# Write-back of edge gates to DRAM in the overflow passes: load the earlier gates, add them on GpSimd and store from the sync queue

A Trainium2 kernel in raw Bass, reviewed for correctness before it was run.

## The reference

~~~python
import numpy as np
import jax
import jax.numpy as jnp
def _softmax(x, axis=-1):
    return jax.nn.softmax(x, axis=axis)
def _gelu(x):
    return jax.nn.gelu(x, approximate=True)
def _silu(x):
    return jax.nn.silu(x)
def _sigmoid(x):
    return jax.nn.sigmoid(x)
def _layernorm(x, axis=-1, eps=1e-5):
    m = jnp.mean(x, axis=axis, keepdims=True)
    v = jnp.var(x, axis=axis, keepdims=True)
    return (x - m) / jnp.sqrt(v + eps)
def _scatter_add(tgt, idx, src, axis=0):
    return tgt.at[idx].add(src)
def _segment_sum(src, seg, n):
    return jax.ops.segment_sum(src, seg, n)
kernel_name = 'mk_adj_seq_d1_adj_256_0780d2'
def setup_inputs(seed: int = 0):
    np.random.seed(seed)
    _w = jnp.asarray
    def _rec_inputs():
        import jax
        import jax.numpy as jnp
        _gk = jax.random.key(seed)
        x = -9.806e-05 + 1 * jax.random.normal(jax.random.fold_in(_gk, 1), (16, 1024, 256), jnp.float32)
        _a = jax.random.bernoulli(jax.random.fold_in(_gk, 2), 0.03125, (1024, 1024))
        _a = jnp.logical_or(_a, jnp.swapaxes(_a, -1, -2))
        _a = jnp.logical_or(_a, jnp.eye(1024, dtype=bool))
        _af = _a.astype(jnp.float32)
        _af = _af * jax.random.uniform(jax.random.fold_in(_gk, 3), (1024, 1024), jnp.float32, 0.05, 0.189921)
        adj = _af
        return x, adj
    x, adj = _rec_inputs()
    def _L0_gnn_setup():
        import jax, jax.numpy as jnp
        import numpy as np
        B, C, D = (16, 128, 256)
        key = jax.random.key(seed)
        ks = jax.random.split(key, 12)
        s = 0.05
        return {'h_t': jax.random.normal(ks[0], (B, C, D), jnp.float32), 'A_a': jax.random.normal(ks[1], (C, C), jnp.float32) * s, 'A_m': jax.random.normal(ks[2], (C, C), jnp.float32) * s, 'W1': jax.random.normal(ks[3], (2 * D, D), jnp.float32) * s, 'b1': jax.random.normal(ks[4], (D,), jnp.float32) * s, 'W2': jax.random.normal(ks[5], (D, 1), jnp.float32) * s, 'b2': jax.random.normal(ks[6], (1,), jnp.float32) * s, 'Wa': jax.random.normal(ks[7], (D, D), jnp.float32) * s, 'ba': jax.random.normal(ks[8], (D,), jnp.float32) * s, 'Wm': jax.random.normal(ks[9], (D, D), jnp.float32) * s, 'bm': jax.random.normal(ks[10], (D,), jnp.float32) * s, 'beta1': jnp.float32(1.0), 'beta2': jnp.float32(1.0), 'beta3': jnp.float32(1.0)}
    _L0_gnn_all = _L0_gnn_setup()
    _L0_gnn_in = {k: v for k, v in _L0_gnn_all.items() if k in ('W1', 'b1', 'W2', 'b2', 'Wa', 'ba', 'Wm', 'bm', 'beta1', 'beta2', 'beta3', )}
    del _L0_gnn_all
    return {
        "x": x,
        "adj": adj,
        "L0_gnn_W1": _L0_gnn_in["W1"],
        "L0_gnn_b1": _L0_gnn_in["b1"],
        "L0_gnn_W2": _L0_gnn_in["W2"],
        "L0_gnn_b2": _L0_gnn_in["b2"],
        "L0_gnn_Wa": _L0_gnn_in["Wa"],
        "L0_gnn_ba": _L0_gnn_in["ba"],
        "L0_gnn_Wm": _L0_gnn_in["Wm"],
        "L0_gnn_bm": _L0_gnn_in["bm"],
        "L0_gnn_beta1": _L0_gnn_in["beta1"],
        "L0_gnn_beta2": _L0_gnn_in["beta2"],
        "L0_gnn_beta3": _L0_gnn_in["beta3"],
    }
def reference(x, adj, L0_gnn_W1, L0_gnn_b1, L0_gnn_W2, L0_gnn_b2, L0_gnn_Wa, L0_gnn_ba, L0_gnn_Wm, L0_gnn_bm, L0_gnn_beta1, L0_gnn_beta2, L0_gnn_beta3):
    import jax
    import jax.numpy as jnp
    def _L0_gnn_ref(h_t, A_a, A_m, W1, b1, W2, b2, Wa, ba, Wm, bm, beta1, beta2, beta3):
        import jax, jax.numpy as jnp
        import numpy as np
        B, C, D = (16, 128, 256)
        d = h_t.shape[-1]
        pre_u = jnp.einsum('bud,dk->buk', h_t, W1[:d])
        pre_v = jnp.einsum('bvd,dk->bvk', h_t, W1[d:])
        hidden = jax.nn.relu(pre_u[:, :, None, :] + pre_v[:, None, :, :] + b1)
        S = jax.nn.sigmoid(jnp.einsum('buvk,ko->buvo', hidden, W2)[..., 0] + b2[0])
        a_t = jnp.einsum('buv,bud->bvd', S * A_a, h_t)
        m_t = jnp.einsum('uv,bud->bvd', A_m, h_t) * h_t
        z_t = beta1 * h_t + beta2 * (jnp.einsum('bvd,de->bve', a_t, Wa) + ba) + beta3 * (jnp.einsum('bvd,de->bve', m_t, Wm) + bm)
        return z_t
    x = _L0_gnn_ref(x, adj, adj, L0_gnn_W1, L0_gnn_b1, L0_gnn_W2, L0_gnn_b2, L0_gnn_Wa, L0_gnn_ba, L0_gnn_Wm, L0_gnn_bm, L0_gnn_beta1, L0_gnn_beta2, L0_gnn_beta3)
    return x
_drawn_inputs = setup_inputs
def setup_inputs(seed=0):
    import zlib
    import numpy as np
    out = dict(_drawn_inputs(seed))
    spreads = {}
    factors = {'L0_gnn_b1': 8.0}
    for name, (base, spread) in spreads.items():
        noise = np.random.default_rng([zlib.crc32(name.encode()), seed]).standard_normal(out[name].shape)
        drawn = base * np.exp(spread * noise) if base else spread * noise
        out[name] = jnp.asarray(drawn.astype(out[name].dtype))
    for name, factor in factors.items():
        out[name] = (out[name] * factor).astype(out[name].dtype)
    return out
~~~

## The kernel before

This version passed the check below.

~~~python
import concourse.bass as bass
from concourse import mybir
from contextlib import ExitStack
def gnn_edges_kernel(nc, x, adj, W1, b1, W2, b2, Wa, ba, Wm, bm, beta1, beta2, beta3, out):
    fp32 = mybir.dt.float32
    fp32r = mybir.dt.float32r
    i32 = mybir.dt.int32
    ALU = mybir.AluOpType
    ACT = mybir.ActivationFunctionType
    AX = mybir.AxisListType.X
    B, N, D = x.shape
    P = 128
    NT, DT = N // P, D // P
    BANK = 512
    UB, VB = 96, 32
    ST = -(-N // UB)
    NB = N // VB
    NU = ST * UB
    TILES = 2
    SLOTS = TILES * P
    PASSES = UB * VB // SLOTS
    BD = B * D
    PARTS = 2
    CH = BD // BANK
    UNITS = CH * TILES
    RING = 4
    BPC = BANK // D
    JUNK = 8
    u_rows = nc.dram_tensor("u_rows", (NU, PARTS, B, D), fp32, kind="Internal").ap()
    v_rows = nc.dram_tensor("v_rows", (N, PARTS, B, D), fp32, kind="Internal").ap()
    hWa_dram = nc.dram_tensor("hWa_dram", (B, N, D), fp32, kind="Internal").ap()
    base_dram = nc.dram_tensor("base_dram", (B, N, D), fp32, kind="Internal").ap()
    gate_dram = nc.dram_tensor("gate_dram", (B, NU, N), fp32, kind="Internal").ap()
    ctx = ExitStack()
    with ctx:
        def sb(name, shape, dt=fp32, scope=ctx):
            return scope.enter_context(nc.sbuf_tensor(name, shape, dt))
        def pb(name, shape, scope=ctx):
            return scope.enter_context(nc.psum_tensor(name, shape, fp32))
        def sem(name):
            return ctx.enter_context(nc.semaphore(name))
        def finish_step(sems):
            nc.all_engine_barrier()
            for s in sems:
                nc.sync.sem_clear(s)
            nc.all_engine_barrier()
        ident = sb("ident", [P, P])
        ones = sb("ones", [1, P])
        betas = sb("betas", [P, 4])
        w2_row = sb("w2_row", [P, D])
        loaded = sem("loaded")
        zeroed = sem("zeroed")
        setup = sem("setup")
        ident_step = sem("ident_step")
        with ExitStack() as phase:
            W1_sb = sb("W1_sb", [P, DT, 2, D], scope=phase)
            Wa_sb = sb("Wa_sb", [P, DT, D], scope=phase)
            Wm_sb = sb("Wm_sb", [P, DT, D], scope=phase)
            b1_row = sb("b1_row", [1, D], scope=phase)
            bias_row = sb("bias_row", [P, 2, D], scope=phase)
            adj_sb = sb("adj_sb", [P, NT, N], scope=phase)
            h = sb("h", [P, NT, D], scope=phase)
            hT = sb("hT", [P, DT, N], scope=phase)
            mT = sb("mT", [P, DT, N], scope=phase)
            base = sb("base", [P, NT, D], scope=phase)
            hWa = sb("hWa", [P, NT, D], scope=phase)
            split = sb("split", [P, NT, PARTS, 2, D], fp32r, scope=phase)
            zero = sb("zero", [NU - N, PARTS * BD], scope=phase)
            wide = pb("wide", [P, 4 * BANK], scope=phase)
            pairs = [pb(f"pair{i}", [P, BANK], scope=phase) for i in range(4)]
            with nc.Block() as block:
                @block.sync
                def _(sp):
                    n = 0
                    for dst, src in ((W1_sb[:, :, 0, :], W1[0:D, :].rearrange("(c p) k -> p c k", p=P)),
                                     (W1_sb[:, :, 1, :], W1[D:2 * D, :].rearrange("(c p) k -> p c k", p=P)),
                                     (Wa_sb[:], Wa.rearrange("(c p) k -> p c k", p=P)),
                                     (Wm_sb[:], Wm.rearrange("(c p) k -> p c k", p=P)),
                                     (b1_row[:], b1.rearrange("(a k) -> a k", a=1)),
                                     (w2_row[:], W2.rearrange("k a -> a k").broadcast_to([P, D])),
                                     (bias_row[:, 0, :], ba.rearrange("(a k) -> a k", a=1).broadcast_to([P, D])),
                                     (bias_row[:, 1, :], bm.rearrange("(a k) -> a k", a=1).broadcast_to([P, D])),
                                     (betas[:, 0:1], beta1.rearrange("(a k) -> a k", a=1).broadcast_to([P, 1])),
                                     (betas[:, 1:2], beta2.rearrange("(a k) -> a k", a=1).broadcast_to([P, 1])),
                                     (betas[:, 2:3], beta3.rearrange("(a k) -> a k", a=1).broadcast_to([P, 1])),
                                     (betas[:, 3:4], b2.rearrange("(a k) -> a k", a=1).broadcast_to([P, 1])),
                                     (adj_sb[:], adj.rearrange("(t p) v -> p t v", p=P))):
                        sp.dma_start(dst, src).then_inc(loaded, 16)
                        n += 16
                    sp.wait_ge(zeroed, 2)
                    sp.dma_start(u_rows[N:NU, :, :, :].rearrange("n q b k -> n (q b k)"),
                                 zero[:]).then_inc(loaded, 16)
                    sp.wait_ge(loaded, n + 16)
                @block.vector
                def _(dve):
                    nc.vector.memset(ones[:], 1.0).then_inc(zeroed, 1)
                    nc.vector.memset(zero[:], 0.0).then_inc(zeroed, 1)
                    dve.wait_ge(loaded, 14 * 16)
                    nc.vector.tensor_scalar(Wa_sb[:], Wa_sb[:], betas[:, 1:2], None, ALU.mult).then_inc(setup, 1)
                    nc.vector.tensor_scalar(Wm_sb[:], Wm_sb[:], betas[:, 2:3], None, ALU.mult).then_inc(setup, 1)
                    nc.vector.tensor_scalar(bias_row[:, 0, :], bias_row[:, 0, :], betas[:, 1:2], None,
                                            ALU.mult).then_inc(setup, 1)
                    dve.wait_ge(setup, 3)
                    nc.vector.scalar_tensor_tensor(out=bias_row[:, 0, :], in0=bias_row[:, 1, :], scalar=betas[:, 2:3],
                                                   in1=bias_row[:, 0, :], op0=ALU.mult, op1=ALU.add).then_inc(setup, 1)
                    dve.wait_ge(setup, 4)
                @block.gpsimd
                def _(pool):
                    nc.gpsimd.memset(ident[:], 0.0).then_inc(ident_step, 1)
                    pool.wait_ge(ident_step, 1)
                    nc.gpsimd.affine_select(out=ident[:], in_=ident[:], compare_op=ALU.not_equal, fill=1.0, base=0,
                                            pattern=[[-1, P]], channel_multiplier=1).then_inc(ident_step, 1)
                    pool.wait_ge(ident_step, 2)
            h_loaded = sem("h_loaded")
            hT_psum = sem("hT_psum")
            hT_ready = sem("hT_ready")
            pre_psum = sem("pre_psum")
            high_ready = sem("high_ready")
            split_ready = sem("split_ready")
            hWa_psum = sem("hWa_psum")
            hWa_ready = sem("hWa_ready")
            msg_psum = sem("msg_psum")
            msg_ready = sem("msg_ready")
            scaled = sem("scaled")
            base_psum = sem("base_psum")
            base_ready = sem("base_ready")
            stored = sem("stored")
            node_sems = [h_loaded, hT_psum, hT_ready, pre_psum, high_ready, split_ready, hWa_psum, hWa_ready,
                         msg_psum, msg_ready, scaled, base_psum, base_ready, stored]
            with nc.Fori(0, B) as b:
                with nc.Block() as block:
                    @block.sync
                    def _(sp):
                        sp.dma_start(h[:], x[b, :, :].rearrange("(t p) d -> p t d", p=P)).then_inc(h_loaded, 16)
                        sp.wait_ge(split_ready, NT)
                        for w, rows in ((0, u_rows), (1, v_rows)):
                            for q in range(PARTS):
                                sp.dma_start(rows[0:N, q, b, :].rearrange("(t p) k -> p t k", p=P),
                                             split[:, :, q, w, :].bitcast(fp32)).then_inc(stored, 16)
                        sp.wait_ge(hWa_ready, NT // 2)
                        sp.dma_start(hWa_dram[b, :, :].rearrange("(t p) d -> p t d", p=P), hWa[:]).then_inc(stored, 16)
                        sp.wait_ge(base_ready, NT // 2)
                        sp.dma_start(base_dram[b, :, :].rearrange("(t p) d -> p t d", p=P), base[:]).then_inc(stored, 16)
                        sp.wait_ge(stored, (2 * PARTS + 2) * 16)
                    @block.tensor
                    def _(pe):
                        pe.wait_ge(h_loaded, 16)
                        for c in range(DT):
                            for t in range(NT):
                                last = nc.tensor.transpose(wide[:, c * N + t * P:c * N + (t + 1) * P],
                                                           h[:, t, c * P:(c + 1) * P], ident[:])
                            last.then_inc(hT_psum, 1)
                        pe.wait_ge(hT_ready, DT)
                        for t in range(NT):
                            if t >= 4:
                                pe.wait_ge(split_ready, t - 3)
                            bank = pairs[t % 4]
                            for c in range(DT):
                                nc.tensor.matmul(bank[:], hT[:, c, t * P:(t + 1) * P],
                                                 W1_sb[:, c, :, :].rearrange("p w k -> p (w k)"),
                                                 start=(c == 0), stop=False)
                            nc.tensor.matmul(bank[:, D:2 * D], ones[0:1, :], b1_row[0:1, :],
                                             start=False, stop=True).then_inc(pre_psum, 1)
                        for c in range(DT):
                            for n in range(N // BANK):
                                for t in range(NT):
                                    last = nc.tensor.matmul(wide[:, c * N + n * BANK:c * N + (n + 1) * BANK],
                                                            h[:, t, c * P:(c + 1) * P],
                                                            adj_sb[:, t, n * BANK:(n + 1) * BANK],
                                                            start=(t == 0), stop=(t == NT - 1))
                        last.then_inc(msg_psum, 1)
                        for t in range(NT):
                            if t % 2 == 0:
                                pe.wait_ge(split_ready, NT // 2 + t // 2 + 1)
                            for c in range(DT):
                                last = nc.tensor.matmul(pairs[t // 2][:, (t % 2) * D:(t % 2 + 1) * D],
                                                        hT[:, c, t * P:(t + 1) * P], Wa_sb[:, c, :],
                                                        start=(c == 0), stop=(c == DT - 1))
                            if t % 2:
                                last.then_inc(hWa_psum, 1)
                        pe.wait_ge(msg_ready, DT)
                        for t in range(NT):
                            if t % 2 == 0:
                                pe.wait_ge(hWa_ready, t // 2 + 1)
                            for c in range(DT):
                                last = nc.tensor.matmul(pairs[t // 2][:, (t % 2) * D:(t % 2 + 1) * D],
                                                        mT[:, c, t * P:(t + 1) * P], Wm_sb[:, c, :],
                                                        start=(c == 0), stop=(c == DT - 1))
                            if t % 2:
                                last.then_inc(base_psum, 1)
                    @block.scalar
                    def _(act):
                        act.wait_ge(hT_psum, 1)
                        nc.scalar.copy(hT[:, 0, :], wide[:, 0:N]).then_inc(hT_ready, 1)
                        for t in range(NT):
                            act.wait_ge(pre_psum, t + 1)
                            nc.scalar.copy(split[:, t, 0, :, :].rearrange("p w k -> p (w k)"),
                                           pairs[t % 4][:]).then_inc(high_ready, 1)
                        for t in range(NT // 2):
                            act.wait_ge(hWa_psum, t + 1)
                            nc.scalar.copy(hWa[:, 2 * t:2 * t + 2, :].rearrange("p t k -> p (t k)"),
                                           pairs[t][:]).then_inc(hWa_ready, 1)
                    @block.vector
                    def _(dve):
                        dve.wait_ge(hT_psum, 2)
                        nc.vector.tensor_copy(hT[:, 1, :], wide[:, N:2 * N]).then_inc(hT_ready, 1)
                        for t in range(NT):
                            dve.wait_ge(high_ready, t + 1)
                            nc.vector.tensor_tensor(split[:, t, 1, :, :].rearrange("p w k -> p (w k)"), pairs[t % 4][:],
                                                    split[:, t, 0, :, :].rearrange("p w k -> p (w k)").bitcast(fp32),
                                                    ALU.subtract).then_inc(split_ready, 1)
                        dve.wait_ge(msg_psum, 1)
                        for c in range(DT):
                            nc.vector.tensor_tensor(mT[:, c, :], wide[:, c * N:(c + 1) * N], hT[:, c, :],
                                                    ALU.mult).then_inc(msg_ready, 1)
                        dve.wait_ge(scaled, 2)
                        for t in range(NT // 2):
                            dve.wait_ge(base_psum, t + 1)
                            rows = base[:, 2 * t:2 * t + 2, :].rearrange("p t k -> p (t k)")
                            nc.vector.tensor_tensor(rows, rows, pairs[t][:], ALU.add).then_inc(base_ready, 1)
                    @block.gpsimd
                    def _(pool):
                        pool.wait_ge(h_loaded, 16)
                        nc.gpsimd.tensor_scalar(base[:], h[:], betas[:, 0:1], None, ALU.mult).then_inc(scaled, 1)
                        pool.wait_ge(scaled, 1)
                        nc.gpsimd.tensor_tensor(base[:], base[:],
                                                bias_row[:, 0, :].rearrange("p (a k) -> p a k", a=1).broadcast_to([P, NT, D]),
                                                ALU.add).then_inc(scaled, 1)
                finish_step(node_sems)
        edges = ctx.enter_context(ExitStack())
        adj_u = sb("adj_u", [UB, ST, N], scope=edges)
        rank_end = sb("rank_end", [UB, ST * N + VB], scope=edges)
        row_start = sb("row_start", [UB, ST * NB + 1], scope=edges)
        row_end = sb("row_end", [UB, ST * NB + 1], scope=edges)
        slot_row = sb("slot_row", [UB, SLOTS], scope=edges)
        slot_col = sb("slot_col", [P, TILES, VB], scope=edges)
        passes_i = sb("passes_i", [1, 1], i32, scope=edges)
        with ExitStack() as phase:
            is_edge = sb("is_edge", [UB, ST * N], scope=phase)
            restart = sb("restart", [UB, N], scope=phase)
            above = sb("above", [UB, UB], scope=phase)
            counts = sb("counts", [UB, ST * NB], scope=phase)
            ones_col = sb("ones_col", [UB, 1], scope=phase)
            full = sb("full", [1, 4], scope=phase)
            levels = sb("levels", [1, PASSES], scope=phase)
            over = sb("over", [1, PASSES], scope=phase)
            start_psum = pb("start_psum", [UB, BANK], scope=phase)
            total_psum = pb("total_psum", [1, BANK], scope=phase)
            a_loaded = sem("a_loaded")
            a_zero = sem("a_zero")
            consts = sem("consts")
            step = sem("step")
            counted = sem("counted")
            summed = sem("summed")
            with nc.Block() as block:
                @block.sync
                def _(sp):
                    whole = N // UB
                    sp.dma_start(adj_u[:, 0:whole, :],
                                 adj[0:whole * UB, :].rearrange("(s p) v -> p s v", p=UB)).then_inc(a_loaded, 16)
                    sp.wait_ge(a_zero, 1)
                    sp.dma_start(adj_u[0:N - whole * UB, whole, :], adj[whole * UB:N, :]).then_inc(a_loaded, 16)
                    sp.wait_ge(a_loaded, 32)
                @block.gpsimd
                def _(pool):
                    nc.gpsimd.memset(above[:], 0.0).then_inc(consts, 1)
                    pool.wait_ge(consts, 1)
                    nc.gpsimd.affine_select(out=above[:], in_=above[:], compare_op=ALU.is_ge, fill=1.0, base=0,
                                            pattern=[[-1, UB]], channel_multiplier=1).then_inc(consts, 1)
                    nc.gpsimd.iota(slot_row[:], pattern=[[1, SLOTS]], base=0, channel_multiplier=0,
                                   allow_small_or_imprecise_dtypes=True).then_inc(consts, 1)
                    nc.gpsimd.iota(slot_col[:], pattern=[[P, TILES], [0, VB]], base=1, channel_multiplier=1,
                                   allow_small_or_imprecise_dtypes=True).then_inc(consts, 1)
                    nc.gpsimd.iota(levels[:], pattern=[[SLOTS, PASSES]], base=0, channel_multiplier=0,
                                   allow_small_or_imprecise_dtypes=True).then_inc(consts, 1)
                @block.vector
                def _(dve):
                    done = [0]
                    def link(ins):
                        done[0] += 1
                        ins.then_inc(step, 1)
                        dve.wait_ge(step, done[0])
                    nc.vector.memset(adj_u[:, ST - 1, :], 0.0).then_inc(a_zero, 1)
                    link(nc.vector.memset(restart[:], 1.0))
                    link(nc.vector.memset(restart[:].rearrange("p (n w) -> p n w", w=VB)[:, :, 0:1], 0.0))
                    link(nc.vector.memset(ones_col[:], 1.0))
                    link(nc.vector.memset(rank_end[:, ST * N:], 0.0))
                    link(nc.vector.memset(row_start[:, ST * NB:], 0.0))
                    link(nc.vector.memset(row_end[:, ST * NB:], 0.0))
                    dve.wait_ge(a_loaded, 32)
                    link(nc.vector.tensor_scalar(is_edge[:], adj_u[:].rearrange("p s v -> p (s v)"), 0.0, None, ALU.not_equal))
                    for s in range(ST):
                        link(nc.vector.tensor_tensor_scan(rank_end[:, s * N:(s + 1) * N], restart[:],
                                                          is_edge[:, s * N:(s + 1) * N], 0.0, ALU.mult, ALU.add))
                    link(nc.vector.tensor_copy(counts[:], rank_end[:, 0:ST * N].rearrange("p (n w) -> p n w", w=VB)[:, :, VB - 1]))
                    nc.vector.memset(full[:], 0.0).then_inc(counted, 1)
                    link(nc.vector.tensor_tensor(rank_end[:, 0:ST * N], rank_end[:, 0:ST * N], is_edge[:], ALU.mult))
                    dve.wait_ge(summed, 1)
                    link(nc.vector.tensor_copy(row_start[:, 0:ST * NB], start_psum[:, 0:ST * NB]))
                    link(nc.vector.tensor_tensor(row_end[:, 0:ST * NB], row_start[:, 0:ST * NB], counts[:], ALU.add))
                    blocks = rank_end[:, 0:ST * N].rearrange("p (n w) -> p n w", w=VB)
                    link(nc.vector.tensor_tensor(blocks, blocks,
                                                 row_start[:, 0:ST * NB].rearrange("p (n a) -> p n a", a=1).broadcast_to([UB, ST * NB, VB]),
                                                 ALU.add))
                    link(nc.vector.tensor_reduce(full[:, 0:1], total_psum[0:1, 0:ST * NB], AX, ALU.max))
                    dve.wait_ge(consts, 5)
                    link(nc.vector.tensor_scalar(over[:], levels[:], full[:, 0:1], None, ALU.is_lt))
                    link(nc.vector.tensor_reduce(full[:, 1:2], over[:], AX, ALU.add))
                    link(nc.vector.tensor_copy(passes_i[:], full[:, 1:2]))
                @block.tensor
                def _(pe):
                    pe.wait_ge(counted, 1)
                    pe.wait_ge(consts, 2)
                    nc.tensor.matmul(start_psum[:, 0:ST * NB], above[:], counts[:], start=True, stop=True)
                    nc.tensor.matmul(total_psum[0:1, 0:ST * NB], ones_col[:], counts[:], start=True, stop=True).then_inc(summed, 1)
        passes = nc.values_load(passes_i[0:1, 0:1], min_val=0, max_val=PASSES)
        rows = [sb(f"rows{i}", [P, PARTS, BD], fp32r, scope=edges) for i in range(2)]
        pick = [sb(f"pick{i}", [P, SLOTS], fp32r, scope=edges) for i in range(2)]
        ge_start = sb("ge_start", [UB, SLOTS], scope=edges)
        u_of_slot = [sb(f"u_of_slot{i}", [P, TILES, UB], scope=edges) for i in range(2)]
        v_of_slot = [sb(f"v_of_slot{i}", [P, TILES, VB], scope=edges) for i in range(2)]
        junk = sb("junk", [P, JUNK, D], scope=edges)
        score = [sb(f"score{i}", [P, TILES, B], scope=edges) for i in range(2)]
        gate = [sb(f"gate{i}", [P, TILES, B], scope=edges) for i in range(2)]
        spread = [sb(f"spread{i}", [P, TILES, B, VB], scope=edges) for i in range(2)]
        placed = [sb(f"placed{i}", [UB, B, VB], scope=edges) for i in range(2)]
        gated = sb("gated", [UB, B, 2 * VB], scope=edges)
        with ExitStack() as phase:
            gather = [pb(f"gather{i}", [P, BANK], scope=phase) for i in range(RING)]
            rank_psum = pb("rank_psum", [P, BANK], scope=phase)
            flip_psum = pb("flip_psum", [P, BANK], scope=phase)
            place_psum = [pb(f"place_psum{i}", [UB, BANK], scope=phase) for i in range(2)]
            rows_loaded = [sem("rows_loaded0"), sem("rows_loaded1")]
            pick_u_part = sem("pick_u_part")
            pick_u = sem("pick_u")
            ranked = sem("ranked")
            v_picked = sem("v_picked")
            flipped = sem("flipped")
            picks_ready = sem("picks_ready")
            gathered = sem("gathered")
            scored = sem("scored")
            gated_slots = sem("gated_slots")
            spread_ready = sem("spread_ready")
            placed_psum = sem("placed_psum")
            placed_ready = sem("placed_ready")
            masked = sem("masked")
            gate_stored = sem("gate_stored")
            edge_sems = [*rows_loaded, pick_u_part, pick_u, ranked, v_picked, flipped, picks_ready, gathered, scored,
                         gated_slots, spread_ready, placed_psum, placed_ready, masked, gate_stored]
            def strip(s, first):
                with nc.Block() as block:
                    def waits(eng, sem_, value):
                        if not isinstance(value, int) or value > 0:
                            eng.wait_ge(sem_, value)
                    def load_v(sp, n, par):
                        for q in range(PARTS):
                            sp.dma_start(rows[par][UB:P, q, :].bitcast(fp32),
                                         v_rows[bass.ds(n * VB, VB), q, :, :].rearrange("n b k -> n (b k)")).then_inc(rows_loaded[par], 16)
                    def store(sp, j):
                        dst = gate_dram[:, bass.ds(s * UB, UB), bass.ds(j * 2 * VB, 2 * VB)].rearrange("b u v -> u b v")
                        if first:
                            sp.dma_start(dst, gated[:]).then_inc(gate_stored, 16)
                        else:
                            sp.dma_start(dst, gated[:], accum_op=ALU.add).then_inc(gate_stored, 16)
                    @block.sync
                    def _(sp):
                        for par in range(2):
                            for q in range(PARTS):
                                sp.dma_start(rows[par][0:UB, q, :].bitcast(fp32),
                                             u_rows[bass.ds(s * UB, UB), q, :, :].rearrange("n b k -> n (b k)")).then_inc(rows_loaded[par], 16)
                            load_v(sp, par, par)
                        for par in range(2):
                            sp.wait_ge(gathered, UNITS * (par + 1))
                            load_v(sp, par + 2, par)
                        with sp.Fori(1, NB // 2 - 1) as j:
                            for par in range(2):
                                sp.wait_ge(gathered, j * (2 * UNITS) + UNITS * (par + 1))
                                load_v(sp, j * 2 + (2 + par), par)
                                if par == 0 and first:
                                    sp.wait_ge(masked, j * 2)
                                    store(sp, j - 1)
                        if first:
                            for j in (NB // 2 - 2, NB // 2 - 1):
                                sp.wait_ge(masked, 2 * (j + 1))
                                store(sp, j)
                            sp.wait_ge(gate_stored, 16 * (NB // 2))
                    @block.tensor
                    def _(pe):
                        def rank(n, par):
                            waits(pe, pick_u, n + 1)
                            waits(pe, v_picked, n)
                            for t in range(TILES):
                                last = nc.tensor.matmul(rank_psum[:, t * VB:(t + 1) * VB],
                                                        pick[par][0:UB, t * P:(t + 1) * P].bitcast(fp32),
                                                        rank_end[:, bass.ds(s * N + n * VB, VB)], start=True, stop=True)
                            last.then_inc(ranked, 1)
                        def flip(n, par):
                            waits(pe, v_picked, n + 1)
                            waits(pe, picks_ready, 2 * n)
                            for t in range(TILES):
                                nc.tensor.transpose(flip_psum[:, t * UB:(t + 1) * UB],
                                                    pick[par][0:UB, t * P:(t + 1) * P].bitcast(fp32), ident[0:UB, 0:UB])
                            for t in range(TILES):
                                last = nc.tensor.matmul(flip_psum[UB:P, 2 * UB + t * P:2 * UB + (t + 1) * P],
                                                        v_of_slot[par][:, t, :], ident[:], start=True, stop=True)
                            last.then_inc(flipped, 1)
                        def place(n, par):
                            waits(pe, spread_ready, TILES * (n + 1))
                            waits(pe, placed_ready, n - 1 if isinstance(n, int) else n + (-1))
                            for t in range(TILES):
                                last = nc.tensor.matmul(place_psum[par][:], u_of_slot[par][:, t, :],
                                                        spread[par][:, t, :, :].rearrange("p b v -> p (b v)"),
                                                        start=(t == 0), stop=(t == TILES - 1))
                            last.then_inc(placed_psum, 1)
                        def one(n, j, par, prev, prev_n):
                            waits(pe, rows_loaded[par], 16 * PARTS * (j + 2))
                            waits(pe, picks_ready, 2 * (n + 1))
                            for c in range(CH):
                                for t in range(TILES):
                                    unit = c * TILES + t
                                    if unit == 6:
                                        rank(n + 1, 1 - par)
                                    if unit == 10 and prev:
                                        place(prev_n, 1 - par)
                                    if unit == 13:
                                        flip(n + 1, 1 - par)
                                    if not isinstance(n, int) or n * UNITS + unit >= RING:
                                        waits(pe, scored, n * UNITS + (unit - RING + 1))
                                    for q in range(PARTS):
                                        last = nc.tensor.matmul(gather[unit % RING][:], pick[par][:, t * P:(t + 1) * P],
                                                                rows[par][:, q, c * BANK:(c + 1) * BANK],
                                                                start=(q == 0), stop=(q == PARTS - 1))
                                    last.then_inc(gathered, 1)
                        rank(0, 0)
                        flip(0, 0)
                        one(0, 0, 0, False, 0)
                        one(1, 0, 1, True, 0)
                        with pe.Fori(1, NB // 2) as j:
                            one(j * 2, j, 0, True, j * 2 + (-1))
                            one(j * 2 + 1, j, 1, True, j * 2)
                        place(NB - 1, 1)
                    @block.vector
                    def _(dve):
                        def pick_rows(n, par):
                            col = s * NB + n
                            waits(dve, gathered, n * UNITS + (-UNITS))
                            nc.vector.tensor_scalar(ge_start[:], slot_row[:], row_start[:, bass.ds(col, 1)], None,
                                                    ALU.is_ge).then_inc(pick_u_part, 1)
                            waits(dve, pick_u_part, n + 1)
                            nc.vector.scalar_tensor_tensor(out=pick[par][0:UB, :], in0=slot_row[:],
                                                           scalar=row_end[:, bass.ds(col, 1)], in1=ge_start[:],
                                                           op0=ALU.is_lt, op1=ALU.mult).then_inc(pick_u, 1)
                        def pick_columns(n, par):
                            waits(dve, ranked, n + 1)
                            waits(dve, spread_ready, n * TILES + (-TILES))
                            nc.vector.tensor_tensor(v_of_slot[par][:], rank_psum[:, 0:TILES * VB].rearrange("p (t v) -> p t v", t=TILES),
                                                    slot_col[:], ALU.is_equal).then_inc(v_picked, 1)
                        def one(n, par):
                            pick_rows(n + 1, 1 - par)
                            waits(dve, gated_slots, n + (-1))
                            for c in range(CH):
                                for t in range(TILES):
                                    unit = c * TILES + t
                                    waits(dve, gathered, n * UNITS + (unit + 1))
                                    for i in range(BPC):
                                        b_ = c * BPC + i
                                        slot = (unit * BPC + i) % JUNK
                                        if i == 0 and unit % 2 == 0:
                                            waits(dve, scored, n * UNITS + (unit - 2))
                                        ins = nc.vector.scalar_tensor_tensor(
                                            out=junk[:, slot, :], in0=gather[unit % RING][:, i * D:(i + 1) * D], scalar=0.0,
                                            in1=w2_row[:], op0=ALU.max, op1=ALU.mult, accum_out=score[par][:, t, b_:b_ + 1])
                                    ins.then_inc(scored, 1)
                                    if unit == 10:
                                        pick_columns(n + 1, 1 - par)
                        pick_rows(0, 0)
                        pick_columns(0, 0)
                        one(0, 0)
                        one(1, 1)
                        with dve.Fori(1, NB // 2) as j:
                            one(j * 2, 0)
                            one(j * 2 + 1, 1)
                    @block.scalar
                    def _(act):
                        def sigmoid(n, par):
                            waits(act, scored, (n + 1) * UNITS)
                            waits(act, spread_ready, n * TILES + (-TILES))
                            nc.scalar.activation(gate[par][:], score[par][:], ACT.Sigmoid, bias=betas[:, 3:4]).then_inc(gated_slots, 1)
                        def take_placed(n, par):
                            waits(act, placed_psum, n + 1)
                            waits(act, masked, n + (-1))
                            nc.scalar.copy(placed[par][:].rearrange("p b v -> p (b v)"), place_psum[par][:]).then_inc(placed_ready, 1)
                        def take_picks(n, par):
                            waits(act, flipped, n + 1)
                            waits(act, placed_psum, n + (-1))
                            nc.scalar.copy(u_of_slot[par][:].rearrange("p t u -> p (t u)"), flip_psum[:, 0:TILES * UB]).then_inc(picks_ready, 1)
                            nc.scalar.copy(pick[par][UB:P, :], flip_psum[UB:P, 2 * UB:2 * UB + SLOTS]).then_inc(picks_ready, 1)
                        def one(n, par, prev, prev_n):
                            if prev:
                                sigmoid(prev_n, 1 - par)
                                take_placed(prev_n, 1 - par)
                            take_picks(n + 1, 1 - par)
                        take_picks(0, 0)
                        one(0, 0, False, 0)
                        one(1, 1, True, 0)
                        with act.Fori(1, NB // 2) as j:
                            one(j * 2, 0, True, j * 2 + (-1))
                            one(j * 2 + 1, 1, True, j * 2)
                        sigmoid(NB - 1, 1)
                        take_placed(NB - 1, 1)
                    @block.gpsimd
                    def _(pool):
                        def spread_gates(n, par):
                            waits(pool, gated_slots, n + 1)
                            waits(pool, placed_psum, n + (-1))
                            for t in range(TILES):
                                nc.gpsimd.tensor_tensor(
                                    spread[par][:, t, :, :],
                                    v_of_slot[par][:, t, :].rearrange("p (a v) -> p a v", a=1).broadcast_to([P, B, VB]),
                                    gate[par][:, t, :].rearrange("p (b a) -> p b a", a=1).broadcast_to([P, B, VB]),
                                    ALU.mult).then_inc(spread_ready, 1)
                        def mask(n, j, par):
                            waits(pool, placed_ready, n + 1)
                            if par == 0:
                                waits(pool, gate_stored, 16 * j)
                            nc.gpsimd.tensor_tensor(
                                gated[:, :, par * VB:(par + 1) * VB], placed[par][:],
                                adj_u[:].rearrange("p s v -> p (s v)")[:, bass.ds(s * N + n * VB, VB)]
                                .rearrange("p (a v) -> p a v", a=1).broadcast_to([UB, B, VB]),
                                ALU.mult).then_inc(masked, 1)
                            if par == 1 and not first:
                                waits(pool, masked, n + 1)
                                store(pool, j)
                        spread_gates(0, 0)
                        mask(0, 0, 0)
                        with pool.Fori(1, NB // 2) as j:
                            spread_gates(j * 2 + (-1), 1)
                            mask(j * 2 + (-1), j - 1, 1)
                            spread_gates(j * 2, 0)
                            mask(j * 2, j, 0)
                        spread_gates(NB - 1, 1)
                        mask(NB - 1, NB // 2 - 1, 1)
                        if not first:
                            pool.wait_ge(gate_stored, 16 * (NB // 2))
                finish_step(edge_sems)
            with nc.Fori(0, ST) as s:
                strip(s, True)
            shifted = sem("shifted")
            with nc.If(passes > 1):
                with nc.Fori(1, passes):
                    with nc.Block() as block:
                        @block.vector
                        def _(dve):
                            nc.vector.tensor_scalar(slot_row[:], slot_row[:], float(SLOTS), None, ALU.add).then_inc(shifted, 1)
                            nc.vector.tensor_scalar(slot_col[:], slot_col[:], float(SLOTS), None, ALU.add).then_inc(shifted, 1)
                            dve.wait_ge(shifted, 2)
                    finish_step([shifted])
                    with nc.Fori(0, ST) as s:
                        strip(s, False)
                    finish_step([shifted])
        edges.close()
        with ExitStack() as phase:
            gate_b = sb("gate_b", [P, NT, N], scope=phase)
            hWa_b = sb("hWa_b", [P, NT, D], scope=phase)
            z = sb("z", [P, NT, D], scope=phase)
            z_psum = [pb(f"z_psum{i}", [P, BANK], scope=phase) for i in range(4)]
            gate_loaded = [sem(f"gate_loaded{i}") for i in range(NT)]
            hWa_loaded = sem("hWa_loaded")
            z_loaded = sem("z_loaded")
            z_summed = sem("z_summed")
            z_ready = sem("z_ready")
            z_stored = sem("z_stored")
            with nc.Fori(0, B) as b:
                with nc.Block() as block:
                    @block.sync
                    def _(sp):
                        sp.dma_start(hWa_b[:], hWa_dram[b, :, :].rearrange("(t p) d -> p t d", p=P)).then_inc(hWa_loaded, 16)
                        for t in range(NT):
                            sp.dma_start(gate_b[:, t, :], gate_dram[b, t * P:(t + 1) * P, :]).then_inc(gate_loaded[t], 16)
                        sp.dma_start(z[:], base_dram[b, :, :].rearrange("(t p) d -> p t d", p=P)).then_inc(z_loaded, 16)
                        sp.wait_ge(z_ready, NT // 2)
                        sp.dma_start(out[b, :, :].rearrange("(t p) d -> p t d", p=P), z[:]).then_inc(z_stored, 16)
                        sp.wait_ge(z_stored, 16)
                    @block.tensor
                    def _(pe):
                        pe.wait_ge(hWa_loaded, 16)
                        for v in range(NT):
                            for t in range(NT):
                                pe.wait_ge(gate_loaded[t], 16)
                                last = nc.tensor.matmul(z_psum[v // 2][:, (v % 2) * D:(v % 2 + 1) * D],
                                                        gate_b[:, t, v * P:(v + 1) * P], hWa_b[:, t, :],
                                                        start=(t == 0), stop=(t == NT - 1))
                            if v % 2:
                                last.then_inc(z_summed, 1)
                    @block.vector
                    def _(dve):
                        dve.wait_ge(z_loaded, 16)
                        for t in range(NT // 2):
                            dve.wait_ge(z_summed, t + 1)
                            rows_ = z[:, 2 * t:2 * t + 2, :].rearrange("p t k -> p (t k)")
                            nc.vector.tensor_tensor(rows_, rows_, z_psum[t][:], ALU.add).then_inc(z_ready, 1)
                finish_step([*gate_loaded, hWa_loaded, z_loaded, z_summed, z_ready, z_stored])
_INS = ['x', 'adj', 'L0_gnn_W1', 'L0_gnn_b1', 'L0_gnn_W2', 'L0_gnn_b2', 'L0_gnn_Wa', 'L0_gnn_ba', 'L0_gnn_Wm',
        'L0_gnn_bm', 'L0_gnn_beta1', 'L0_gnn_beta2', 'L0_gnn_beta3']
_OUTS = [((16, 1024, 256), 'float32')]
def kernel(**inputs):
    import numpy as _np
    import concourse.bacc as _bacc
    from concourse import mybir as _mybir
    from concourse.bass_utils import run_bass_kernel_spmd as _run
    nc = _bacc.Bacc("TRN2", target_bir_lowering=False, num_devices=1)
    arrays, args = {}, []
    for name in _INS:
        a = _np.asarray(inputs[name])
        a = _np.ascontiguousarray(a.reshape(1) if a.ndim == 0 else a)
        arrays[f"in_{name}_dram"] = a
        args.append(nc.dram_tensor(f"in_{name}_dram", a.shape, _mybir.dt.from_np(a.dtype), kind="ExternalInput").ap())
    for i, (shape, dtype) in enumerate(_OUTS):
        dt = _mybir.dt.from_np(_np.dtype(dtype))
        args.append(nc.dram_tensor(f"out_{i}_dram", shape, dt, kind="ExternalOutput").ap())
    gnn_edges_kernel(nc, *args)
    r = _run(nc, [arrays], core_ids=[0])
    got = tuple(r.results[0][f"out_{i}_dram"] for i in range(len(_OUTS)))
    return got[0]
~~~

## The change

Blocks with more than 256 edges need extra passes, and each extra pass must add its gates to those already in `gate_dram`. The change replaces the accumulating DMA issued from GpSimd with an explicit read, add and write. The sync engine loads the earlier block pair into a new buffer `earlier`, GpSimd adds it into `gated`, and the sync engine stores the sum. First and later passes now share one store path on the sync queue, with two new semaphores for the handshake.

~~~diff
--- before.py
+++ after.py
@@ -324,8 +324,9 @@
         gate = [sb(f"gate{i}", [P, TILES, B], scope=edges) for i in range(2)]
         spread = [sb(f"spread{i}", [P, TILES, B, VB], scope=edges) for i in range(2)]
         placed = [sb(f"placed{i}", [UB, B, VB], scope=edges) for i in range(2)]
         gated = sb("gated", [UB, B, 2 * VB], scope=edges)
+        earlier = sb("earlier", [UB, B, 2 * VB], scope=edges)
         with ExitStack() as phase:
             gather = [pb(f"gather{i}", [P, BANK], scope=phase) for i in range(RING)]
             rank_psum = pb("rank_psum", [P, BANK], scope=phase)
             flip_psum = pb("flip_psum", [P, BANK], scope=phase)
@@ -344,10 +345,13 @@
             placed_psum = sem("placed_psum")
             placed_ready = sem("placed_ready")
             masked = sem("masked")
             gate_stored = sem("gate_stored")
+            earlier_loaded = sem("earlier_loaded")
+            merged = sem("merged")
             edge_sems = [*rows_loaded, pick_u_part, pick_u, ranked, v_picked, flipped, picks_ready, gathered, scored,
-                         gated_slots, spread_ready, placed_psum, placed_ready, masked, gate_stored]
+                         gated_slots, spread_ready, placed_psum, placed_ready, masked, gate_stored,
+                         earlier_loaded, merged]
             def strip(s, first):
                 with nc.Block() as block:
                     def waits(eng, sem_, value):
                         if not isinstance(value, int) or value > 0:
@@ -356,13 +360,14 @@
                         for q in range(PARTS):
                             sp.dma_start(rows[par][UB:P, q, :].bitcast(fp32),
                                          v_rows[bass.ds(n * VB, VB), q, :, :].rearrange("n b k -> n (b k)")).then_inc(rows_loaded[par], 16)
                     def store(sp, j):
-                        dst = gate_dram[:, bass.ds(s * UB, UB), bass.ds(j * 2 * VB, 2 * VB)].rearrange("b u v -> u b v")
-                        if first:
-                            sp.dma_start(dst, gated[:]).then_inc(gate_stored, 16)
-                        else:
-                            sp.dma_start(dst, gated[:], accum_op=ALU.add).then_inc(gate_stored, 16)
+                        place_ = gate_dram[:, bass.ds(s * UB, UB), bass.ds(j * 2 * VB, 2 * VB)].rearrange("b u v -> u b v")
+                        waits(sp, masked, (j + 1) * 2)
+                        if not first:
+                            sp.dma_start(earlier[:], place_).then_inc(earlier_loaded, 16)
+                            waits(sp, merged, j + 1)
+                        sp.dma_start(place_, gated[:]).then_inc(gate_stored, 16)
                     @block.sync
                     def _(sp):
                         for par in range(2):
                             for q in range(PARTS):
@@ -375,16 +380,13 @@
                         with sp.Fori(1, NB // 2 - 1) as j:
                             for par in range(2):
                                 sp.wait_ge(gathered, j * (2 * UNITS) + UNITS * (par + 1))
                                 load_v(sp, j * 2 + (2 + par), par)
-                                if par == 0 and first:
-                                    sp.wait_ge(masked, j * 2)
+                                if par == 0:
                                     store(sp, j - 1)
-                        if first:
-                            for j in (NB // 2 - 2, NB // 2 - 1):
-                                sp.wait_ge(masked, 2 * (j + 1))
-                                store(sp, j)
-                            sp.wait_ge(gate_stored, 16 * (NB // 2))
+                        for j in (NB // 2 - 2, NB // 2 - 1):
+                            store(sp, j)
+                        sp.wait_ge(gate_stored, 16 * (NB // 2))
                     @block.tensor
                     def _(pe):
                         def rank(n, par):
                             waits(pe, pick_u, n + 1)
@@ -529,9 +531,10 @@
                                 .rearrange("p (a v) -> p a v", a=1).broadcast_to([UB, B, VB]),
                                 ALU.mult).then_inc(masked, 1)
                             if par == 1 and not first:
                                 waits(pool, masked, n + 1)
-                                store(pool, j)
+                                waits(pool, earlier_loaded, 16 * (j + 1))
+                                nc.gpsimd.tensor_tensor(gated[:], gated[:], earlier[:], ALU.add).then_inc(merged, 1)
                         spread_gates(0, 0)
                         mask(0, 0, 0)
                         with pool.Fori(1, NB // 2) as j:
                             spread_gates(j * 2 + (-1), 1)
@@ -539,10 +542,8 @@
                             spread_gates(j * 2, 0)
                             mask(j * 2, j, 0)
                         spread_gates(NB - 1, 1)
                         mask(NB - 1, NB // 2 - 1, 1)
-                        if not first:
-                            pool.wait_ge(gate_stored, 16 * (NB // 2))
                 finish_step(edge_sems)
             with nc.Fori(0, ST) as s:
                 strip(s, True)
             shifted = sem("shifted")
~~~

## The check

The check is the build for the chip, then a run in the instruction-level simulator with its race detector on. The run must end, and the outputs must be finite and agree with the reference within bounds. The ways it can end:

A. it passes
B. a data race: two accesses to the same memory (SBUF, PSUM or DRAM) that nothing orders, a PSUM bank conflict among them
C. a semaphore race: a wait that different increments can meet, or an increment or clear that is not ordered with a wait and can change what the wait sees
D. deadlock or hang: instructions wait on each other for ever, whether the build finds the cycle, the simulator stops, or the run times out
E. NaN or inf turns up in an output or on the way
F. wrong values: finite, but they differ from the reference by more than the check allows
G. a read of memory that was never written or still holds another tile's data, or an access out of bounds
H. the build refuses the kernel: no space, an operand or instruction that the hardware rules do not allow, or a check of the builder such as low-precision accumulation
I. the chip stops the program with an error

## The review, before the run

Constants: NB = 32, so there are 16 stores per strip. UB = 96, ST = 11, NU = 1056, PASSES = 12.

**Handshake in later passes (highest risk).** For pair j, SP waits `masked` >= 2(j+1), issues the load into `earlier`, and waits `merged` >= j+1. Pool, in `mask(2j+1, j, 1)`, raises `masked` to 2j+2 before it waits `earlier_loaded` >= 16(j+1). The load therefore never depends on the merge, and no cycle forms. After the add, `merged` becomes j+1 and SP stores.

**SP blocked while PE needs rows.** In trip j at par 0, SP has seen `gathered` = (2j+1)·16 and issued `load_v(2j+2)`. It then waits `masked` >= 2j. That needs `place(2j-1)`, which PE runs at unit 10 of `one(2j)`, already finished. Rows for block 2j+1 were requested in the previous trip. Pool reaches `mask(2j-1)` after `mask(2j-2, j-1, 0)`, which needs `gate_stored` 16(j-1), the store of the trip before. Nothing waits on a later SP instruction.

**Trip counts.** The loop runs j = 1..14 and stores 0..13; the tail stores 14 and 15. The last waits are `masked` 32, `merged` 16, `earlier_loaded` 256 and `gate_stored` 256. Pool merges once in each of the 15 loop trips and once after, which makes 16. The first-pass waits equal the old ones: store(j-1) gives (j-1+1)·2 = 2j.

**`earlier`.** Load j+1 overwrites it only after SP has waited `merged` >= j+1, so Pool's read is finished. Across strips, the barriers of `finish_step` order it. The load fills all [96, 16, 64] elements.

**`gated`.** The wait `waits(pool, masked, n + 1)` covers both half-writes before the in-place add, across the Q7 cores too. The store follows `merged`. The next pair's first write waits `gate_stored` 16(j+1), and its par 1 write comes later on Pool.

**`gate_dram`.** The load of place j finishes before its store through `earlier_loaded`, Pool and `merged`. Store j and load j+1 touch different columns. The first pass writes all 1056 rows and 1024 columns, so no unwritten byte is read. Padding rows hold zero because `adj_u` is zeroed there. SP's closing `gate_stored` wait is now unconditional, so removing Pool's is safe.

**Semaphore races.** At most one store and one load are in flight. Store j+1 needs `masked` 2j+4, behind Pool's wait for store j, and each load is confirmed through `merged` before the next. Both new semaphores are in `edge_sems`. Every increment is waited for before the barrier and clear. They stay at zero in first-pass strips.

**Build.** `earlier` adds 4096 B per partition. The main edge buffers are `adj_u` 45056, `rank_end` 45184, `rows` 65536, `junk` 8192 and `spread` 8192. With the rest, the sum is about 196,250 B, below the roughly 208 KiB that the Trainium skill's SBUF page gives as usable. No PSUM is added. The symbolic forms `j - 1`, `16 * (...)` and `(n + 1) * UNITS` were already in use. The load has the same access pattern as the existing dynamic store, and no cast or accumulate remains, so the sync queue is legal. The Pool add is fp32, SBUF only, with equal shapes.

**Numerics.** A later pass gives zero outside its slots, so the sum equals the old accumulate. With edge density about 0.0615, an ordinary block holds about 189 edges and a diagonal one about 219 with deviation about 15. Often `passes` is 1 and the new path only has to build; if it runs, the trace above holds.

Least trusted: the `masked` / `earlier_loaded` / `merged` exchange in `store` and `mask`, since SP now stalls there between row loads. The numbers close it.

Chances: A 93%, B 2%, C 1%, D 1%, E 0.3%, F 0.7%, G 0.5%, H 1.3%, I 0.2%.

Forecast: A.

## The result

The version passed the check.

## Which parts matter

Each of these was run through the same check:

- the change without its part at lines 360 to 364 (from `dst = gate_dram[:, bass.ds(s * UB, UB), bass.ds(j * 2 * VB, 2 * VB)].r`) of the kernel before: was refused by the build ("ValueError: only gpsimd (software DGE) can do dma accum on TRN2, not the sync queue /   line 559, in gnn_edges_kernel: strip(s, False) /   line 369, in strip: @block.sync")
- the change without its part at lines 379 to 386 (from `if par == 0 and first:`) of the kernel before: passed the check

## Why

The two reduced runs divide the change into what the check executed and what it only built.

**The later passes were built but not executed.** The second reduced run puts back the old sync loop, with `if par == 0 and first:` and `if first:` around the tail. In a later-pass strip that version never calls `store`, so nothing raises `earlier_loaded`. Pool would still reach `waits(pool, earlier_loaded, 16 * (j + 1))` in `mask` and wait for ever. That version passed, so the body of `nc.If(passes > 1)` cannot have run. `passes` comes from `adj` alone, which the part does not touch, so the full change skipped the body as well. No block held more than 256 edges.

**What ran: the first pass.** `store` now begins with `waits(sp, masked, (j + 1) * 2)`. Called as `store(sp, j - 1)`, it waits for 2j, the same value as the old `sp.wait_ge(masked, j * 2)`. The tail calls wait for 30 and 32, also as before. Trips 1 to 14 store pairs 0 to 13 and the tail stores 14 and 15, which meets the closing wait of 16·16 = 256. `gated` is reused only after `waits(pool, gate_stored, 16 * j)`, an unchanged line. Without the `masked` wait in `store`, the DMA could read `gated` while Pool writes it (not run).

**What had to build.** Sync now calls `store` in every strip, so the accumulate had to leave it. The first reduced run keeps the old body of `store`, and the build refuses it: "only gpsimd (software DGE) can do dma accum on TRN2, not the sync queue". The traceback names `strip(s, False)`, so code that never runs must still be legal. `earlier` adds 4096 B per partition. The tensors live then sum to about 196,250 B, under the roughly 208 KiB usable.

**The merge, by reading only (not run).** In code order, Pool raises `masked` to 2j+2 in `mask(2j+1, j, 1)` and only then waits for `earlier_loaded`. SP waits for `masked` and only then issues the load. Had Pool's wait for `earlier_loaded` stood ahead of its second `masked` increment, SP would wait for Pool and Pool for SP.

`waits(pool, masked, n + 1)` orders the two half-writes of `gated` before the in-place add. `waits(sp, merged, j + 1)` orders the add before the store and before the next load into `earlier`.

SP stalls in `store` between two row loads. By then it has seen `gathered` reach 32j+16, so `place` for block 2j-1, issued at unit 10 of block 2j, is behind it. Pool's earlier `gate_stored` wait is met by the previous trip's store.

Both new semaphores are in `edge_sems`. If they were left out, the second later-pass strip would find `earlier_loaded` at 256 and could add stale data.

**Not settled.** No run shows the sum of load, add and store to be right, or its ordering to be free of races. The pass establishes the first-pass path and the legality of the rest.

## On a chip

The load, add and store of the later passes did not execute even in the simulator, as the second reduced run implies, so a graph with a block above 256 edges would run code that no run shown here has executed. By the code, the add waits on `masked` before it reads both halves of `gated`. That is the wait the Trainium skill's GPSIMD page asks for when one Pool instruction reads partitions another core wrote, though each core here works on its own partitions. No chip run is shown.

## The review in hindsight

The forecast of A was right. The steps that carry the result are "The first-pass waits equal the old ones: store(j-1) gives (j-1+1)·2 = 2j", the SBUF sum of about 196,250 B, and the note that "no cast or accumulate remains, so the sync queue is legal". The first reduced run confirms the last point from the other side, because the accumulate on the sync queue is what the build refuses.

The review also saw that "Often `passes` is 1 and the new path only has to build". The second reduced run shows that this was the case here. Its weakness is that it left the point at "often". It gave a mean of about 219 and a deviation of about 15 for one diagonal block. It did not carry that over the 32 column blocks that meet the diagonal to say how likely a second pass was.

The handshake that it ranked as least trusted was therefore not tested by the check. Its trace of that handshake stands as reading, and no error in it was found, but the pass does not confirm it.

## What to carry to other kernels

When a change rewrites code behind a runtime condition, find out whether the check's inputs take that branch. If a version that must hang in the branch still passes, the branch did not run, and its ordering rests on reading alone. Code in an untaken branch must still meet the build's rules: moving a DMA from GpSimd to the sync queue means removing any accumulate, which the build refuses there.
